# A change to a kernel

A Trainium2 kernel in raw Bass. Each change is traced through the code before it is run; then its result is given, and at the end why.

## The inputs

From the reference program:

~~~python
kernel_name = 'mk_seq_postln_d1_jaxref_r8_557d6e'
~~~

The reference program's inputs, by name, type and shape:

~~~text
L0_attn_x: float32 [8, 512, 128]
L0_attn_Wq: float32 [128, 128]
L0_attn_Wk: float32 [128, 64]
L0_attn_Wv: float32 [128, 64]
L0_attn_Wo: float32 [128, 128]
L0_attn_lambda_q1: float32 [4]
L0_attn_lambda_k1: float32 [4]
L0_attn_lambda_q2: float32 [4]
L0_attn_lambda_k2: float32 [4]
L0_attn_rms_w: float32 [8]
L0_ffn_router_w: float32 [128, 8]
L0_ffn_router_b: float32 [8]
L0_ffn_w1: float32 [8, 128, 1024]
L0_ffn_w2: float32 [8, 512, 128]
~~~

## The kernel

This version passes the check below. Parts that the changes do not touch are left out, as marked.

~~~python
import math
from contextlib import ExitStack
import numpy as np
import concourse.bass as bass
from concourse import mybir
F32 = mybir.dt.float32
BF16 = mybir.dt.bfloat16
U32 = mybir.dt.uint32
I32 = mybir.dt.int32
ALU = mybir.AluOpType
ACT = mybir.ActivationFunctionType
AX = mybir.AxisListType
B, T, E = 8, 512, 128
P = 128
H, KVH = 16, 8
HD = E // H // 2
NI = T // P
NX = 8
FFN = 512
NF = FFN // P
LAMBDA_INIT = 0.8 - 0.6 * math.exp(-0.3 * 12)
RMS_EPS, LN_EPS = 1e-6, 1e-5
MASKED = -1e30
BIG = 3e38
MINUS_ONES = float(np.uint32(0xBF80BF80).view(np.float32))
Q_PART = [0, 0, 0, 1, 1, 2]
K_PART = [0, 1, 2, 0, 1, 0]
TERMS = len(Q_PART)
L = 64
NB = T // L
KROWS = TERMS * HD
MAXROWS = 3
VW = 2 * HD + 1
SUPER = KVH // 2
NS = B * SUPER
CH = [0, 8, 1, 7, 2, 6, 3, 5, 4]
NC = len(CH)
NU = 2 * NC
LAG = 2
PHASES = NS + LAG
# ... lines 41 to 51 stand in the diff
NSLOT = B * T // SLOT + NX - 1
NTILE = B * T // P
PAD = T + SLOT
REGION = B * T + PAD
GROUP_BATCH = [B - 3, B - 2, B - 1]
FULL = [-((NX * (SLOT - 1) - T * (b + 1)) // SLOT) for b in GROUP_BATCH[:2]]
COUNT = [FULL[0], FULL[1] - FULL[0], NSLOT - FULL[1]]
FIRST = [0, FULL[0], FULL[1]]
BLOCKS = B * T // P + NX - 1 - 2 * FULL[1]
SHORT = 2 * COUNT[2] - BLOCKS
PAIRS = COUNT[2] - SHORT
ORDER = list(range(COUNT[2]))
COLUMN = list(range(FIRST[2])) + [FIRST[2] + i for i in ORDER]
WIDE = [2] * FIRST[2] + [2 if i < PAIRS else 1 for i in ORDER]
def before(j, steps):
    return sum(steps(i) for i in range(j))
def ln_before(j):
    return before(j, lambda i: 2 + 3 * WIDE[i])
def norm_before(j):
    return before(j, lambda i: WIDE[i])
def roots_before(j):
    return before(j, lambda i: 1 + WIDE[i])
def outs_before(j, par):
    return before(j, lambda i: 16 * WIDE[i] if i % 2 == par else 0)
SORTED_ROWS = NX * REGION + PAD
RING = 4
# ... lines 78 to 95 stand in the diff
    for b in range(B - 1):
        for name, (lag, first, steps) in JOBS.items():
            if b == B - 3 and name == "place":
                first = 8
            if b == B - 2 and name in JOBS_SHORT:
                lag, first = JOBS_SHORT[name]
                if (SUPER * b + lag, first) == (g, u):
                    for k in range(steps):
                        yield name, b, k
            else:
                k = (g - SUPER * b - lag) * NU + u - first
                if 0 <= k < steps:
                    yield name, b, k
def chain_at(name, g, t):
    for b in range(B - 1):
        lag, slot = {B - 3: CHAIN_GROUP, B - 2: CHAIN_SHORT}.get(b, CHAIN)[name]
        if (SUPER * b + lag, slot) == (g, t):
            return b
    return None
def uses(g, t):
    found = []
    for slot, name, lag in PAIR_USES:
        if slot == t and 0 <= g - lag < NS and (name, g - lag) not in TAIL_NO:
            found.append((name, g - lag))
    for slot, name, lag in BATCH_USES:
        b = (g - lag) // SUPER
        if slot == t and (g - lag) % SUPER == 0 and 1 <= b < B:
            found.append((name, b))
    for name in CHAIN_USES:
        b = chain_at(name, g, t)
# ... lines 126 to 128 left out
def rings():
    nat, st, nat_out, st_out = {}, {}, 0, 0
    nat_at, st_at = [], []
    for g in range(PHASES):
        for t in range(NC):
            if g < NS:
# ... lines 135 to 138 left out
            if 0 <= g - LAG < NS:
                for u in (2 * t, 2 * t + 1):
                    st["exp", g - LAG, u] = len(st_at)
# ... lines 142 to 155 left out
def build(nc, xT, x, wq, wv, wo, lam, rms, router_w, router_b, w12, c_rope, c_sign, c_ident, c_mask, c_tri, c_iota,
          c_rows, c_pad, out):
    with ExitStack() as ctx:
# ... lines 159 to 162 left out
        def sem(name):
            return ctx.enter_context(nc.semaphore(name))
        qk_parts = nc.dram_tensor("qk_parts", (B, 2, TERMS, HD // 2, 2, SUPER * 2, 4, T), BF16).ap()
        max_rows = nc.dram_tensor("max_rows", (NS, 2, 3, 2, 2, NB, L), BF16).ap()
# ... lines 167 to 183 left out
        lam_d = sb("lam_d", [P, 4])
# ... lines 185 to 191 left out
        xr = sb("xr", [P, 4, T])
        rot = sb("rot", [P, 2, T])
# ... lines 194 to 230 left out
        BT = [P, NI, NX]
        logit = sb("logit", BT)
        less = sb("less", BT)
        chance = sb("chance", BT)
# ... lines 235 to 284 left out
        xr_flat = xr[:, :, :].rearrange("p i t -> p (i t)")
        xs = xr_flat[:, 0:XS].rearrange("p (n a d) -> p n a d", n=RING, a=SLOT // P)
        xst = xr_flat[:, XS:XS + 2 * SLOT].rearrange("p (n t) -> p n t", n=2)
        w_slots = [wbuf[:, n, :] for n in range(RING)] + \
                  [work[:, 3 * FFN * n:3 * FFN * n + 3 * FFN] for n in range(WRING - RING)]
        sa = sb("sa", [P, NF, SLOT])
        u_s = sb("u_s", [P, 2, NF, SLOT])
        ymix, ynorm = (sb(name, [P, 2, SLOT // P, E]) for name in ("ymix", "ynorm"))
        bst2 = sb("bst2", [P, SLOT // P, 6])
        bag2 = sb("bag2", [P, 2, SLOT // P, 2])
        var2 = sb("var2", [P, 2, SLOT // P])
        rstd2 = sb("rstd2", [P, 2, SLOT // P])
        shift2 = sb("shift2", [P, 2, SLOT // P])
        banks = [bank(f"bank{i}") for i in range(8)]
        nat_b, st_b, pv_b = banks[0:3], banks[3:7], banks[7]
        s_wq = sem("s_wq")
        s_wv = sem("s_wv")
        s_bits = sem("s_bits")
        s_sign = sem("s_sign")
        s_rope = sem("s_rope")
        s_spread = sem("s_spread")
        s_early = sem("s_early")
        s_rows = sem("s_rows")
        s_const = sem("s_const")
        s_kminus = sem("s_kminus")
        s_xt = sem("s_xt")
        s_xn = sem("s_xn")
        s_half = sem("s_half")
        s_mzero = sem("s_mzero")
        s_vzero = sem("s_vzero")
        s_lam = sem("s_lam")
        s_lexp = sem("s_lexp")
# ... lines 317 to 323 stand in the diff
        s_vaug = sem("s_vaug")
        s_qd = [sem(f"s_qd{i}") for i in range(SUPER)]
        s_kd = [sem(f"s_kd{i}") for i in range(SUPER)]
        s_nat = sem("s_nat")
        s_nfree = sem("s_nfree")
        s_mt = sem("s_mt")
        s_msp = sem("s_msp")
        s_mw = sem("s_mw")
        s_mrow = [sem(f"s_mrow{i}") for i in range(SUPER)]
        s_st = sem("s_st")
        s_sfree = sem("s_sfree")
        s_pv = sem("s_pv")
        s_ot = sem("s_ot")
        s_low = sem("s_low")
        s_floor = sem("s_floor")
        s_post = sem("s_post")
        s_rstd = sem("s_rstd")
        s_ss = sem("s_ss")
        s_sum = sem("s_sum")
        s_newton = sem("s_newton")
        s_bn = sem("s_bn")
        s_x1 = sem("s_x1")
        s_tail = sem("s_tail")
        s_tfree = sem("s_tfree")
        s_zero = sem("s_zero")
        s_rt = sem("s_rt")
        s_rexp = sem("s_rexp")
        s_total = sem("s_total")
        s_pos = sem("s_pos")
        s_group = sem("s_group")
# ... lines 354 to 375 left out
        def wait(eng, s, n):
            if not isinstance(n, int) or n > 0:
                eng.wait_ge(s, n)
# ... lines 379 to 409 left out
        consts = [(ident[:, :], c_ident), (wo_s[:, :], wo),
# ... lines 411 to 418 left out
        def rotated(bn, a):
            return 6 * (bn - 1) + 3 * a
        def write_part(eng, bn, a, only, done=None):
            wait(eng, s_split[a], 4 * bn + PART_DONE[only])
            for term, part in TERMS_OF[a]:
                if part == only:
                    eng.dma_start(qk_parts[bn, a, term].rearrange("d f x w t -> (d f x w) t"),
                                  parts[:, a, part, :]).then_inc(done or s_written[a], 16)
        def write_parts(eng, bn, a):
            for part in range(len(PART_DONE)):
                write_part(eng, bn, a, part)
        def group_of(s, r):
            return L * (s % SUPER // 2) + L // 2 * r
        def load_rows(eng, dst, s, a, done):
            for r in range(2):
                lo = group_of(s, r)
                eng.dma_start(dst[lo:lo + KROWS, s % 2].rearrange("p v j t -> p (v j t)"),
                              qk_parts[s // SUPER, a, :, :, :, 2 * (s % SUPER) + r].rearrange("m d f w t -> (m d f) (w t)"))\
                    .then_inc(done, 16)
        STORED = 16 * TERMS
        EARLY = 16 * K_PART.count(0)
        def written(a, batches):
            return STORED * batches - (EARLY if a and batches else 0)
        LOADED = 16 * 2
        MAXED = 16 * 2
        @block.sync
        def _(sp):
            def max_out(s):
                wait(sp, s_sfree, ST_OUT[ST_NO["turn_max", s]])
                for j in range(2):
                    sp.dma_start(max_rows[s, :, :, :, j].rearrange("r k v q l -> (r k v) q l"),
                                 mturn[:, L * j:L * j + L]).then_inc(s_mw, 16)
            def max_in(s):
                wait(sp, s_mw, 32 * (s + 1))
                for r in range(2):
                    lo = group_of(s, r) + KROWS
                    sp.dma_start(qd[lo:lo + MAXROWS, s % 2].rearrange("p v j t -> p (v j t)"),
                                 max_rows[s, r].rearrange("k v j q l -> k (v j q l)")).then_inc(s_mrow[s % SUPER], 16)
            sp.dma_start(xt_s[:, :], xT[:, 0]).then_inc(s_xt, 16)
            def swap(bn, a):
# ... lines 459 to 465 stand in the diff
                    wait(sp, s_st, ST_NO["exp", s - SUPER, NU - 1] + 1)
                for a, dst, done in ((1, kd, s_kd), (0, qd, s_qd)):
                    if s or a:
                        wait(sp, s_written[a], written(a, b + 1))
                        load_rows(sp, dst, s, a, done[q])
            sp.dma_start(bits[:, :, :], c_mask).then_inc(s_bits, 16)
            write_parts(sp, 0, 0)
            write_part(sp, 0, 1, 2)
            sp.wait_ge(s_kminus, 1)
            sp.wait_ge(s_early, EARLY)
            operands(0)
            sp.wait_ge(s_first, 3)
            sp.dma_start(xt_s[:, :], xT[:, 1]).then_inc(s_xt, 16)
            for g in range(PHASES):
                if g == 2:
# ... lines 481 to 492 stand in the diff
                        write_parts(sp, batch_of(g, a - 3), a)
                b = batch_of(g, -2)
                if b and b + 1 < B:
                    wait(sp, s_sfree, ST_OUT[ST_NO["v", b]])
                    sp.dma_start(xt_s[:, :], xT[:, b + 1]).then_inc(s_xt, 16)
                for b in range(B - 1):
                    if g == SUPER * b + (CHAIN_SHORT if b == B - 2 else CHAIN)["wo"][0] + 1:
                        emptied(sp, "wo", b)
                        sp.dma_start(xn[:, :, :], x[(b + 1) * T:(b + 2) * T, :].rearrange("(i p) d -> p i d", p=P))\
                            .then_inc(s_xn, 16)
            def weights(j):
                if j in FIRST:
                    sp.wait_ge(s_es, FIRST.index(j) + 1)
                if j == RING:
                    sp.wait_ge(s_pv, NPV * NS)
                wait(sp, s_y, j - WRING + 1)
                c = COLUMN[j]
                row = sp.value_load(es_i[0:1, c:c + 1], min_val=0, max_val=(NX - 1) * P)
                sp.dma_start(w_slots[j % WRING], w12[bass.ds(row, P), :]).then_inc(s_wg[j % WRING], 16)
            AHEAD = {RING: list(range(RING, FIRST[2])), FIRST[2]: [FIRST[2]]}
            BEHIND, k = {}, FIRST[2] + 1
            for j in range(FIRST[2], NSLOT):
                BEHIND[j] = list(range(k, min(k + 1 + (j - FIRST[2]) % 2, NSLOT, j + WRING)))
                k += len(BEHIND[j])
            for j in range(RING):
                weights(j)
            wait(sp, s_rot, rotated(B, 0))
            for j in range(NSLOT):
                if j == RING:
                    sp.wait_ge(s_pad, 1)
# ... lines 523 to 545 left out
        def _(pe):
# ... lines 547 to 550 left out
            def mask(bk, lo, h, wide, table, first, step, cols, start):
                for c in range(2):
                    pe.matmul(bk[L * c:L * c + L, :].rearrange("p (n t) -> p n t", t=L)[:, first:first + step * (wide - 1) + 1:step, cols],
                              unit_h[lo:lo + L // 2, h, :], table[lo:lo + L // 2, h, 0:wide, cols],
                              start=start, stop=True, skip_group_check=not start)
            def nat_mask(s, u):
                i = CH[u // 2]
                bk, lo = nat_bank(s, u), group_of(s, u % 2)
                first, step, wide = (NB - 1 - i, i, 2) if 0 < i < NB else (NB - 1, 1, 1)
                mask(bk, lo, 0, wide, mask_h, first, step, slice(0, L), True)
                mask(bk, lo, 1, wide, mask_h, first, step, slice(L // 2, L), False)
            def nat_part(s, u, second):
                i = CH[u // 2]
                bk, lo, wa = nat_bank(s, u), group_of(s, u % 2), L * (NB - i)
                n, cols, keys = (i - 1, slice(wa, T), T - wa) if second else (NB - 1 - i, slice(0, wa), wa)
                for c in range(2):
                    m = pe.matmul(bk[L * c:L * c + L, cols], qd[lo:lo + KROWS, s % 2, second, c, L * n:L * n + L],
                                  kd[lo:lo + KROWS, s % 2, second, c, 0:keys],
                                  start=False, stop=True, skip_group_check=True)
                return m
            def st_mask(s, u):
                i = CH[u // 2]
                bk, lo = st_bank(s, u), group_of(s, 1 - u % 2)
                step, wide = (NB - i, 2) if 0 < i < NB else (NB, 1)
                mask(bk, lo, 1, wide, turned_h, 0, step, slice(0, L), True)
                mask(bk, lo, 0, wide, turned_h, 0, step, slice(0, L // 2), False)
            def st_part(s, u, second):
                i = CH[u // 2]
                bk, lo, wa = st_bank(s, u), group_of(s, 1 - u % 2), L * (NB - i)
                n, cols, queries = (NB - i, slice(wa, T), slice(wa, T)) if second else (i, slice(0, wa), slice(L * i, T))
                for c in range(2):
                    m = pe.matmul(bk[L * c:L * c + L, cols],
                                  kd[lo:lo + KROWS + MAXROWS, s % 2, second, c, L * n:L * n + L],
                                  qd[lo:lo + KROWS + MAXROWS, s % 2, second, c, queries],
                                  start=False, stop=True, skip_group_check=True)
                return m
            def scores(g, u):
                i = CH[u // 2]
                has_nat, has_st = g < NS, 0 <= g - LAG < NS
# ... lines 590 to 595 left out
                if has_st:
                    s = g - LAG
# ... lines 598 to 602 left out
                for second in order:
# ... lines 604 to 607 left out
                    if has_st:
                        m = st_part(g - LAG, u, second)
                        if second == order[-1]:
                            m.then_inc(s_st, 1)
            def pv(s, piece):
                kv, vb = 2 * (s % SUPER), (s // SUPER) % 2
                step, lo, hi = PIECES[piece]
                of = STEPS[step]
                wait(pe, s_sfree, ST_OUT[ST_NO["exp", s, 2 * max(of) + 1]])
                if piece == 0:
# ... lines 618 to 620 left out
                for v in range(2):
                    pos = of[v]
                    kb = CH[pos] if v == 0 else NB - CH[pos]
                    for r in range(2):
                        t = 2 * v + r
                        back = L * kb if v == 0 else 0
                        m = pe.matmul(pv_b[32 * t:32 * t + 32, lo:hi], v_aug[:, vb, kv + v, kb, :],
                                      prob[:, pos, r, lo - back:hi - back],
                                      start=piece == 0, stop=True, skip_group_check=True)
                m.then_inc(s_pv, 1)
            def project_first(a, bk):
                wait(pe, s_xr, 2)
                for c in range(4):
                    lo, f = 32 * c, c % 2
                    pe.matmul(bk[lo:lo + 32, :], wq_s[:, 2 * a, lo:lo + 32], xr[:, 2 * f, :], start=True, stop=False)
                wait(pe, s_xr, 4)
                wait(pe, s_sign, 16 + a + 1)
                for c in range(4):
                    lo, f = 32 * c, c % 2
                    m = pe.matmul(bk[lo:lo + 32, :], wq_s[:, 2 * a + 1, lo:lo + 32], xr[:, 2 * f + 1, :], start=False,
# ... lines 641 to 646 left out
            def use(name, n):
# ... lines 648 to 654 left out
                if name == "turn_max":
# ... lines 656 to 658 left out
                elif name == "turn_ot":
# ... lines 660 to 663 left out
                elif name == "turn_attn":
# ... lines 665 to 668 left out
                elif name == "wo":
                    pe.wait_ge(s_won, 1)
                    emptied(pe, "turn_attn", n)
# ... lines 672 to 674 left out
                elif name == "turn_x1":
# ... lines 676 to 678 left out
                elif name == "router":
                    emptied(pe, "turn_x1", n)
# ... lines 681 to 684 left out
                elif name == "rank":
# ... lines 686 to 721 left out
            for g in range(PHASES):
                for t in range(NC):
# ... lines 724 to 727 left out
                    if g < len(WARM):
                        warm(sum(WARM[g][t:t + 1]))
                    if 0 <= g - LAG < NS:
                        for piece in PV_AT.get(t, []):
                            pv(g - LAG, piece)
                    if 0 <= g - LAG - 1 < NS:
                        for piece in PV_TAIL_AT.get(t, []):
                            pv(g - LAG - 1, piece)
            def turn_x(j):
                k, n = j // RING, j % RING
                if j == 0:
                    wait(pe, s_sfree, ST_OUT[-1])
                wait(pe, s_xs[n], 16 * (k + 1))
                wait(pe, s_xst, j)
                for a in range(WIDE[j]):
                    m = pe.transpose(banks[4][:, a * P:(a + 1) * P], xs[:, n, a, 0:E], ident[:, :])
                m.then_inc(s_xturn, 1)
            def hidden(j, between=None):
                k, n = j // RING, j % RING
                if j == 0:
                    wait(pe, s_nfree, NAT_OUT[-1])
                wait(pe, s_xst, j + 1)
                wait(pe, s_wg[j % WRING], 16 * (j // WRING + 1))
                for f in range(NF):
                    wait(pe, s_u, NF * (j - 1) + f + 1)
                    for h in range(2):
                        m = pe.matmul(banks[f][:, h * SLOT:h * SLOT + P * WIDE[j]],
                                      w_slots[j % WRING][:, h * FFN + f * P:h * FFN + (f + 1) * P], xst[:, n % 2, 0:P * WIDE[j]],
                                      start=h == 0, stop=True, skip_group_check=h == 1)
                    m.then_inc(s_h, 1)
                    if between and between[0] == f:
                        use(between[1], B - 1)
            def down(j):
                n = j % RING
                wait(pe, s_u, NF * (j + 1))
                if j >= 2:
                    wait(pe, s_ln, ln_before(j - 2) + 1 + WIDE[j - 2])
                for a in range(WIDE[j]):
                    for f in range(NF):
                        m = pe.matmul(banks[5 + n % 2][:, a * P:(a + 1) * P],
                                      u_s[:, n % 2, f, a * P:(a + 1) * P],
# ... lines 769 to 775 stand in the diff
            hidden(0)
            turn_x(1)
            hidden(1)
            turn_x(2)
            down(0)
            use("turn_attn", B - 1)
            hidden(2, (0, "wo"))
            turn_x(3)
            down(1)
            use("turn_x1", B - 1)
            hidden(3, (0, "router"))
            use("rank", B - 1)
            turn_x(4)
            down(2)
            hidden(4)
            turn_x(5)
            down(3)
            hidden(5)
            turn_x(6)
            down(4)
            hidden(6)
            turn_x(7)
            down(5)
            for j in range(FIRST[2], NSLOT):
                hidden(j)
                if j + 1 < NSLOT:
                    turn_x(j + 1)
                down(j - 1)
            down(NSLOT - 1)
        @block.scalar
        def _(act):
# ... lines 807 to 810 left out
            def exp(s, u):
# ... lines 812 to 814 left out
                if s:
                    piece = max(n for n in range(NPV) if pos in STEPS[PIECES[n][0]])
                    wait(act, s_pv, NPV * (s - 1) + piece + 1)
                nc.scalar.activation(prob[:, pos, r, :], st_b[no % ST_RING][:, :], ACT.Exp,
                                     scale=HD ** -0.5).then_inc(s_sfree, 1)
            def take_v(src, bn, done):
                for j in range(2):
                    for h in range(2):
                        nc.scalar.activation(v_aug[L * j:L * j + L, bn % 2, :, h:NB:2, VW * j:VW * j + 2 * HD],
# ... lines 824 to 826 left out
            def take(name, n):
# ... lines 828 to 835 left out
                if name == "turn_max":
                    wait(act, s_mw, 32 * n)
                    dst, src = mturn[:, :], bk[0:96, 0:P // 2].bitcast(BF16)
                elif name == "turn_ot":
# ... lines 840 to 844 left out
                elif name == "turn_attn":
                    if n:
                        emptied(act, "wo", n - 1)
                    dst, src = dt_s[:, :], bk[:, :]
                elif name in "qk":
                    a = "qk".index(name)
                    wait(act, s_split[a], 4 * n)
                    dst, src = rot[:, a, :], bk[:, :]
                else:
                    if n:
                        emptied(act, "router", n - 1)
                    dst, src = x1t[:, :], bk[:, :]
                nc.scalar.activation(dst, src, ACT.Copy).then_inc(free, 1)
            def chances(b):
                wait(act, s_rt, RT_STEPS * b + 2)
                wait(act, s_rt, RT_STEPS * (b - 1) + 9)
                nc.scalar.activation(chance[:, :, :].rearrange("p i e -> p (i e)"),
                                     less[:, :, :].rearrange("p i e -> p (i e)"), ACT.Exp).then_inc(s_rexp, 1)
            def take_ot(s):
                wait(act, s_pv, NPV * (s + 1))
                nc.scalar.activation(ot[:, :], pv_b[:, :], ACT.Copy).then_inc(s_ot, 1)
            def part(a, k):
                if k == 0:
                    wait(act, s_first, a + 1)
                wait(act, s_split[a], 2 * k)
                nc.scalar.activation(parts[:, a, k, :], (banks[a][:, :], rest[:, a, :])[k], ACT.Copy)\
                    .then_inc(s_split[a], 1)
            for i in range(2):
                wait(act, s_spread, 4 + i + 1)
                nc.scalar.activation(rope[:, i, :], banks[ROPE_BANK[4 + i]][:, :], ACT.Copy).then_inc(s_rows, 1)
            for a in range(2):
                for k in range(2):
                    part(a, k)
            write_part(act, 0, 1, 1)
            act.wait_ge(s_first, 3)
            act.wait_ge(s_vzero, 3)
            take_v(banks[4], 0, s_vaug)
            wait(act, s_written[0], STORED)
            load_rows(act, qd, 0, 0, s_qd[0])
            act.wait_ge(s_qd[0], LOADED)
# ... lines 885 to 895 stand in the diff
                        exp(g - LAG, 2 * t + 1)
                    for name, n in uses(g, t):
                        take(name, n)
# ... lines 899 to 904 stand in the diff
                wait(act, s_outs[n % 2], outs_before(j, j % 2))
                for a in range(WIDE[j]):
                    nc.scalar.activation(ynorm[:, n % 2, a, :], ymix[:, n % 2, a, :], ACT.Identity,
                                         bias=shift2[:, n % 2, a:a + 1],
                                         scale=rstd2[:, n % 2, a:a + 1]).then_inc(s_norm, 1)
            def take_x(j):
                wait(act, s_xturn, j + 1)
                wait(act, s_h, NF * (j - 1))
                nc.scalar.copy(xst[:, j % 2, 0:P * WIDE[j]], banks[4][:, 0:P * WIDE[j]]).then_inc(s_xst, 1)
            def silu(j):
                for f in range(NF):
                    if (j, f) == (3, 2):
                        normalise(0)
                    if (j, f) == (3, NF - 1):
                        chances(B - 1)
                    wait(act, s_h, NF * j + f + 1)
                    wait(act, s_u, NF * (j - 1) + f + 1)
                    nc.scalar.activation(sa[:, f, 0:P * WIDE[j]], banks[f][:, 0:P * WIDE[j]], ACT.Silu).then_inc(s_silu, 1)
            take_ot(NS - 1)
            take("turn_ot", NS - 1)
            silu(0)
            take_x(1)
            silu(1)
            take_x(2)
            take("turn_attn", B - 1)
            silu(2)
            take_x(3)
            take("turn_x1", B - 1)
            silu(3)
            silu(4)
            take_x(5)
            normalise(1)
            silu(5)
            take_x(6)
            normalise(2)
            for j in range(6, 9):
                silu(j)
                normalise(j - 3)
            normalise(6)
            for j in range(9, NSLOT):
                silu(j)
                normalise(j - 2)
        @block.gpsimd
        def _(pool):
            pool.memset(half[:, :], -0.5).then_inc(s_half, 1)
            pool.memset(kd[:, :, :, :, :].rearrange("p n v j t -> p (n v j t)").bitcast(F32), MINUS_ONES)\
                .then_inc(s_kminus, 1)
            pool.memset(v_aug[:, :, :, :, :].rearrange("p b k n v -> p (b k n v)"), 0.0).then_inc(s_vzero, 1)
            for j in range(2):
                pool.wait_ge(s_vzero, j + 1)
                pool.memset(v_aug[L * j:L * j + L, :, :, :, VW * j + 2 * HD:VW * j + VW]
                            .rearrange("p b k n v -> p (b k n) v"), 1.0).then_inc(s_vzero, 1)
            def rotate(bn, a):
# ... lines 958 to 964 stand in the diff
            def split(bn, a, k):
                wait(pool, s_split[a], 4 * bn + k)
                if k == 0:
                    wait(pool, s_rot, rotated(bn, a) + 3)
                if k != 1:
                    wait(pool, s_written[a], written(a, bn))
                if a and k == 0 and bn == 1:
                    pool.wait_ge(s_early, EARLY)
                if k == 0:
                    m = nc.gpsimd.tensor_copy(parts[:, a, 0, :], rot[:, a, :])
                elif k == 1:
                    m = nc.gpsimd.tensor_tensor(rest[:, a, :], rot[:, a, :], parts[:, a, 0, :], ALU.subtract)
                elif k == 2:
                    m = nc.gpsimd.tensor_copy(parts[:, a, 1, :], rest[:, a, :])
                else:
                    m = nc.gpsimd.tensor_tensor(parts[:, a, 2, :], rest[:, a, :], parts[:, a, 1, :], ALU.subtract)
                m.then_inc(s_split[a], 1)
            def split_max(s):
                src = mt[:, s % 2, :, :, :].rearrange("p r v q -> p r (v q)")
                n = 4 * s
                wait(pool, s_mt, 2 * (s + 1))
                if s:
                    wait(pool, s_sfree, ST_OUT[ST_NO["turn_max", s - 1]])
                nc.gpsimd.tensor_copy(msplit[:, :, 0, :], src).then_inc(s_msp, 1)
                wait(pool, s_msp, n + 1)
                nc.gpsimd.tensor_tensor(mrest[:, :, :], src, msplit[:, :, 0, :], ALU.subtract).then_inc(s_msp, 1)
                wait(pool, s_msp, n + 2)
                nc.gpsimd.tensor_copy(msplit[:, :, 1, :], mrest[:, :, :]).then_inc(s_msp, 1)
                wait(pool, s_msp, n + 3)
                nc.gpsimd.tensor_tensor(msplit[:, :, 2, :], mrest[:, :, :], msplit[:, :, 1, :], ALU.subtract)\
# ... lines 995 to 998 left out
            def over_total(b):
                emptied(pool, "turn_ot", SUPER * b + SUPER - 1)
                if b == 0:
                    pool.wait_ge(s_lam, 3)
# ... lines 1003 to 1046 left out
            def rms_norm(b):
                wait(pool, s_newton, NEWTON * (b + 1))
                wait(pool, s_post, 4 * b + 3)
                if b:
                    wait(pool, s_sfree, ST_OUT[ST_NO["turn_attn", b - 1]])
# ... lines 1052 to 1067 left out
            def sort(b):
# ... lines 1069 to 1082 left out
            for g in range(PHASES):
                for t in range(NC):
                    if t == 0 and 0 <= g - 1 < NS:
# ... lines 1086 to 1109 left out
                    b = chain_at("norm", g, t)
                    if b is not None:
                        layer_norm(b)
                    b = chain_at("sort", g, t)
                    if b is not None:
                        sort(b)
# ... lines 1116 to 1139 left out
            sort(B - 1)
# ... lines 1141 to 1147 left out
                scatter(j - 1)
            scatter(LAST - 1)
            spread(NSLOT - 2)
            spread(NSLOT - 1)
            scatter(NSLOT - 2)
            scatter(NSLOT - 1)
        @block.vector
        def _(dve):
            V = nc.vector
            V.memset(cnt[:, 0, :], 0.0).then_inc(s_zero, 1)
            V.memset(last[:, NX:NX + 1], 0.0).then_inc(s_zero, 1)
            V.memset(row0[:, NX:NX + 1], float(NX * REGION)).then_inc(s_mzero, 1)
            V.memset(row02[:, :, NX:NX + 1], float(NX * REGION)).then_inc(s_mzero, 1)
            def first_rest(a, k):
                wait(dve, s_split[a], 2 * k + 1)
                src, dst = ((banks[a][:, :], rest[:, a, :]), (rest[:, a, :], parts[:, a, 2, :]))[k]
                V.tensor_tensor(dst, src, parts[:, a, k, :], ALU.subtract).then_inc(s_split[a], 1)
            dve.wait_ge(s_xt, 16)
            for a in range(2):
                for n in (2 * a, 2 * a + 1):
                    dve.wait_ge(s_spread, n + 1)
                    V.tensor_tensor(xr[:, ROPE_ORDER[n], :], xt_s[:, :], banks[ROPE_BANK[n]][:, :], ALU.mult)\
                        .then_inc(s_xr, 1)
                if a == 0:
                    dve.wait_ge(s_sign, 16)
                    dve.wait_ge(s_wq, 16)
                V.tensor_tensor(wq_s[:, 2 * a + 1, :], wq_s[:, 2 * a + 1, :], sign[:, :], ALU.mult)\
                    .then_inc(s_sign, 1)
            V.memset(mr[:, :, :, :, :].rearrange("p a r i n -> p (a r i n)"), -BIG).then_inc(s_mzero, 1)
            for a in range(2):
# ... lines 1178 to 1188 stand in the diff
                V.tensor_scalar(rms_c[:, :], rms_s[:, :], (1.0 - LAMBDA_INIT) * math.sqrt(2 * HD), None, ALU.mult)\
                    .then_inc(s_lam, 1)
                dve.wait_ge(s_lam, 4)
                V.tensor_scalar(wo_n[:, :], wo_s[:, :], rms_c[:, 0:1], None, ALU.mult).then_inc(s_won, 1)
                V.tensor_copy(x1_all[:, :, E + 1].bitcast(U32), io_token).then_inc(s_zero, 1)
            def first_guess(b, k):
                n = NEWTON * b
                if k == 0:
                    wait(dve, s_ss, b + 1)
                    wait(dve, s_newton, n)
                    V.tensor_scalar(nv[:, :], ss[:, :], -0.5, None, ALU.mult).then_inc(s_newton, 1)
                elif k == 1:
                    V.tensor_scalar(nint[:, :], ss[:, :].bitcast(I32), 1, None, ALU.logical_shift_right)\
                        .then_inc(s_newton, 1)
                else:
                    wait(dve, s_newton, n + 2)
                    V.tensor_scalar(rinv[:, :].bitcast(I32), nint[:, :], -1.0, float(0x5F3759DF), ALU.mult, ALU.add)\
                        .then_inc(s_newton, 1)
            def row_max(s, u):
                no, i = NAT_NO["max", s, u], CH[u // 2]
                if u < 2:
                    wait(dve, s_mt, 2 * (s - 1))
                wait(dve, s_nat, no + 1)
                V.tensor_reduce(mr[:, s % 2, u % 2, i, i:i + NB],
                                nat_b[no % NAT_RING][:, :].rearrange("p (n t) -> p n t", t=L), AX.X, ALU.max)\
                    .then_inc(s_nfree, 1)
            def pair_max(s):
                wait(dve, s_nfree, NAT_OUT[NAT_NO["max", s, NU - 1]])
                wait(dve, s_msp, 4 * (s - 2) + 2)
                V.tensor_reduce(mt[:, s % 2, :, 0, ::-1], mr[:, s % 2, :, 0:NB, 0:NB], AX.X, ALU.max).then_inc(s_mt, 1)
                V.tensor_reduce(mt[:, s % 2, :, 1, :], mr[:, s % 2, :, 1:NC, NB:2 * NB], AX.X, ALU.max).then_inc(s_mt, 1)
            def take(name, n):
# ... lines 1221 to 1224 left out
                if name == "wo":
# ... lines 1226 to 1229 left out
                elif name == "router":
# ... lines 1231 to 1238 left out
            def stats(b, k):
                if k < NI:
                    emptied(dve, "wo", b)
# ... lines 1242 to 1248 left out
            def choose(b, k):
                n, new = RT_STEPS * b, chosen[:, b % 2, :, :]
                wait(dve, s_rt, n + k)
                if k == 0:
                    emptied(dve, "router", b)
# ... lines 1254 to 1272 left out
            def chance_of(b, k):
                wait(dve, s_rt, RT_STEPS * b + 8 + k)
                if k == 0:
                    wait(dve, s_rexp, b + 1)
                    V.tensor_reduce(rsum[:, :], chance[:, :, :], AX.X, ALU.add).then_inc(s_rt, 1)
                else:
                    V.reciprocal(x1_all[:, NI * b:NI * b + NI, E], rsum[:, :]).then_inc(s_rt, 1)
            def place_of(b, k):
                wait(dve, s_rt, RT_STEPS * b + 10 + k)
                if k == 0:
                    emptied(dve, "rank", b)
# ... lines 1284 to 1291 left out
            def job(name, b, k):
                if name == "guess":
                    first_guess(b, k)
                elif name == "stats":
                    stats(b, k)
                elif name == "choose":
                    choose(b, k)
                elif name == "chance":
# ... lines 1300 to 1371 left out
                V.scalar_tensor_tensor(row02[:, 0, 0:NX], moved[:, :], -float(SLOT), io_region, ALU.mult, ALU.add)
                step(V.scalar_tensor_tensor(row02[:, 1, 0:NX], blocks[:, 0, :], float(SLOT), io_region, ALU.mult, ALU.add))
                step(V.tensor_tensor(drow2[:, :, :], row02[:, :, 1:NX + 1], row02[:, :, 0:NX], ALU.subtract))
                step(V.tensor_tensor(pm2[:, :, :, :], past2[:, :, :, :], over(drow2[:, :, :], by_slot, 2), ALU.mult))
                step(V.tensor_reduce(base2[:, :, :], pm2[:, :, :, :], AX.X, ALU.add))
                V.scalar_tensor_tensor(base_f[:, 0:n], base2[:, 0, :], row02[:, 0, 0:1], io_off[:, 0:n], ALU.add, ALU.add)
                step(V.tensor_scalar(sums2[:, 0:n], base2[:, 1, :], row02[:, 1, 0:1], float(NX * REGION), ALU.add, ALU.min))
                step(V.tensor_tensor(base_f[:, 0:n], base_f[:, 0:n], sums2[:, 0:n], ALU.min))
                V.tensor_copy(base_i[:, j0:j0 + n], base_f[:, 0:n]).then_inc(s_base, 1)
            def valid_rows():
                n = COUNT[2]
                per, lanes = [P, n, NX], [P, n, SLOT // P]
                step(V.tensor_tensor(last[:, 0:NX], io_region, total[:, 2, :], ALU.add))
                step(V.tensor_tensor(dlast[:, :], last[:, 1:NX + 1], last[:, 0:NX], ALU.subtract))
                step(V.tensor_tensor(pm[:, 0:n, :], past[:, 0:n, :], over(dlast[:, :], per, 1), ALU.mult))
                step(V.tensor_reduce(sums[:, 0:n], pm[:, 0:n, :], AX.X, ALU.add))
                step(V.scalar_tensor_tensor(sums2[:, 0:n], sums[:, 0:n], last[:, 0:1], base_f[:, 0:n],
                                            ALU.add, ALU.subtract))
                V.tensor_tensor(valid[:, :, :], over(io_lane, lanes, 1), over(sums2[:, 0:n], lanes, 2), ALU.is_lt)\
                    .then_inc(s_valid, 1)
            dve.wait_ge(s_mzero, 3)
            for g in range(PHASES):
                for u in range(NU):
                    if g < NS:
                        row_max(g, u)
                    if u % 2:
                        for name, n in uses(g, u // 2):
                            take(name, n)
                    for name, b, k in jobs_at(g, u):
                        job(name, b, k)
# ... lines 1402 to 1407 stand in the diff
            heads = at[:, :, :].rearrange("p (n j) v -> p n j v", j=2)
            per_head = [P, NH, 2 * HD]
            def last_difference():
                emptied(dve, "turn_ot", NS - 1)
                wait(dve, s_post, 4 * b7)
                V.tensor_tensor(heads[:, :, 0, :], values[:, :, 0, 0:2 * HD], over(values[:, :, 1, 2 * HD], per_head, 2),
                                ALU.mult).then_inc(s_low, 1)
                V.scalar_tensor_tensor(heads[:, :, 1, :], values[:, :, 1, 0:2 * HD], lam_n[:, 0:1],
                                       over(values[:, :, 0, 2 * HD], per_head, 2), ALU.mult, ALU.mult).then_inc(s_post, 1)
                wait(dve, s_floor, 3 * b7)
                V.tensor_tensor(both[:, :], values[:, :, 0, 2 * HD], values[:, :, 1, 2 * HD], ALU.mult)\
                    .then_inc(s_floor, 1)
                wait(dve, s_low, 2 * b7 + 1)
                wait(dve, s_post, 4 * b7 + 1)
                V.tensor_tensor(dif[:, :, :], heads[:, :, 0, :], heads[:, :, 1, :], ALU.add).then_inc(s_post, 1)
                wait(dve, s_floor, 3 * b7 + 1)
                V.scalar_tensor_tensor(floor[:, :], both[:, :], FLOOR, both[:, :], ALU.mult, ALU.mult)\
                    .then_inc(s_floor, 1)
                wait(dve, s_post, 4 * b7 + 2)
                V.tensor_tensor(sq[:, :, :], dif[:, :, :], dif[:, :, :], ALU.mult).then_inc(s_post, 1)
            def last_sum():
                wait(dve, s_post, 4 * b7 + 3)
                wait(dve, s_newton, NEWTON * b7)
                V.tensor_reduce(ss[:, :], sq[:, :, :], AX.X, ALU.add).then_inc(s_ss, 1)
            def last_rms():
                m = NEWTON * b7
                wait(dve, s_ss, B)
                wait(dve, s_floor, 3 * b7 + 2)
                V.scalar_tensor_tensor(ss[:, :], ss[:, :], 1.0, floor[:, :], ALU.mult, ALU.add).then_inc(s_ss, 1)
                wait(dve, s_ss, B + 1)
# ... lines 1438 to 1453 left out
                emptied(dve, "turn_attn", b7 - 1)
# ... lines 1455 to 1510 left out
            take("wo", b7)
            for k in range(JOBS["stats"][2]):
                stats(b7, k)
# ... lines 1514 to 1519 left out
            take("router", b7)
            for k in range(JOBS["choose"][2]):
                choose(b7, k)
            gate(3, (0, 1, 2))
            take_x(4)
            take("rank", b7)
            for k in range(JOBS["chance"][2]):
                chance_of(b7, k)
            for k in range(JOBS["place"][2]):
# ... lines 1529 to 1548 left out
def kernel(L0_attn_x, L0_attn_Wq, L0_attn_Wk, L0_attn_Wv, L0_attn_Wo, L0_attn_lambda_q1, L0_attn_lambda_k1,
# ... lines 1550 to 1574 left out
    before = (np.arange(P)[:, None] < np.arange(P)[None, :]).astype(f)
# ... lines 1576 to 1592 left out
    arrays = {
        "xT": x.T.reshape(P, B, T), "x": x, "wq": np.stack([Wq[:, q_col], Wq[:, q_swap], Wk[:, k_col], Wk[:, k_swap]], 1),
        "wv": np.asarray(L0_attn_Wv), "wo": np.asarray(L0_attn_Wo),
# ... lines 1596 to 1616 left out
~~~

## The check

Each version is built for the chip and then run in the instruction-level simulator with its race detector on. The run must end, and the outputs must be finite and agree with the reference within bounds. A version can fail by a data race, a semaphore race, a deadlock, NaN or inf, wrong values, a read of memory that it has not written, or a refusal by the build. The simulator fills memory that was never written with NaN and refuses most reads of bytes that still belong to an earlier tile.

## Change 1, to the kernel above

~~~diff
--- before.py
+++ after.py
@@ -41,11 +41,11 @@
 STEPS = [(0, 1), (2, 3), (3, 2), (4, 5), (5, 4), (6, 7), (7, 6), (8, 8)]
 PIECES = [(0, 0, 256), (0, 256, T), (2, 448, T), (1, 64, 288), (1, 288, T), (4, 384, T), (3, 128, T), (5, 192, T),
           (6, 320, T), (7, 256, T)]
-PV_AT = {3: [0], 5: [1, 2], 6: [3], 7: [4, 5], 8: [6]}
-PV_TAIL_AT = {0: [7], 1: [8, 9]}
+PV_AT = {4: [0], 6: [1, 2], 7: [3], 8: [4, 5]}
+PV_TAIL_AT = {0: [6], 1: [7], 2: [8, 9]}
 NPV = len(PIECES)
 WARM_WAIT = 46
-WARM = [[3, 3, 0, 3, 3, 3, 3, 3, 5], [3, 3, 0, 3, 3, 3, 3, 3, 3], [3, 3, 1]]
+WARM = [[3, 3, 3, 0, 3, 3, 3, 3, 5], [3, 3, 3, 0, 3, 3, 3, 3, 3], [3, 3, 2, 1]]
 NEWTON = 15
 FLOOR = 2 * HD * RMS_EPS
 SLOT = 256
@@ -78,18 +78,18 @@
 WRING = 10
 LAST = NSLOT - 2
 XW = E + 2
-PAIR_USES = [(2, "turn_max", 1), (4, "turn_ot", 3)]
-BATCH_USES = [(2, "q", -4), (2, "k", -3), (2, "v", -2)]
+PAIR_USES = [(4, "turn_max", 1), (5, "turn_ot", 3)]
+BATCH_USES = [(3, "q", -4), (3, "k", -3), (3, "v", -2)]
 FOR_DVE = ("wo", "router", "rank")
-CHAIN = {"turn_attn": (8, 6), "wo": (9, 6), "norm": (10, 1), "turn_x1": (10, 6), "router": (11, 2),
-         "chances": (11, 6), "rank": (12, 1), "sort": (12, 3)}
+CHAIN = {"turn_attn": (8, 5), "wo": (9, 5), "norm": (10, 1), "turn_x1": (10, 7), "router": (11, 3),
+         "chances": (11, 7), "rank": (12, 1), "sort": (12, 3)}
 CHAIN_SHORT = {"turn_attn": (8, 2), "wo": (8, 4), "norm": (8, 5), "turn_x1": (9, 1), "router": (9, 3),
                "chances": (9, 4), "rank": (9, 6), "sort": (9, 7)}
 CHAIN_USES = ["turn_attn", "wo", "turn_x1", "router", "rank"]
 TAIL = [("turn_ot", NS - 1)] + [(name, B - 1) for name in CHAIN_USES]
 TAIL_NO = {use: n for n, use in enumerate(TAIL)}
 CHAIN_GROUP = {**CHAIN, "rank": (12, 2), "sort": (12, 6)}
-JOBS = {"guess": (7, 8, 3), "stats": (9, 14, 6), "choose": (11, 6, 8), "chance": (12, 0, 2),
+JOBS = {"guess": (7, 8, 3), "stats": (9, 16, 6), "choose": (11, 8, 8), "chance": (12, 0, 2),
         "place": (12, 4, 3)}
 JOBS_SHORT = {"stats": (8, 9), "choose": (9, 7), "chance": (9, 12), "place": (9, 13)}
 def jobs_at(g, u):
@@ -317,7 +317,7 @@
         s_won = sem("s_won")
         s_first = sem("s_first")
         s_xr = sem("s_xr")
-        s_swap = sem("s_swap")
+        s_swap = [sem("s_swap_q"), sem("s_swap_k")]
         s_rot = sem("s_rot")
         s_split = [sem("s_split_q"), sem("s_split_k")]
         s_written = [sem("s_written_q"), sem("s_written_k")]
@@ -459,7 +459,7 @@
                 wait(sp, s_sfree, ST_OUT[ST_NO["qk"[a], bn]])
                 for half in range(2):
                     lo, other = P // 2 * half, P // 2 * (1 - half)
-                    sp.dma_start(xr[lo:lo + P // 2, 2 * a + 1, :], rot[other:other + P // 2, a, :]).then_inc(s_swap, 16)
+                    sp.dma_start(xr[lo:lo + P // 2, 2 * a + 1, :], rot[other:other + P // 2, a, :]).then_inc(s_swap[a], 16)
             def operands(s):
                 b, q = s // SUPER, s % SUPER
                 if s >= SUPER:
@@ -481,12 +481,11 @@
                     sp.dma_start(x_sorted[NX * REGION:SORTED_ROWS, :], c_pad).then_inc(s_spare, 16)
                 if g + 1 < NS:
                     operands(g + 1)
-                if 0 <= g - 1 < NS:
-                    max_out(g - 1)
                 for a in range(2):
                     if batch_of(g, a - 4):
                         swap(batch_of(g, a - 4), a)
                 if 0 <= g - 1 < NS:
+                    max_out(g - 1)
                     max_in(g - 1)
                 for a in range(2):
                     if batch_of(g, a - 3):
@@ -769,7 +768,7 @@
                                       w_slots[j % WRING][:, 2 * FFN + f * P:2 * FFN + (f + 1) * P],
                                       start=f == 0, stop=f == NF - 1)
                 m.then_inc(s_y, 1)
-            for piece in (7, 8, 9):
+            for piece in (6, 7, 8, 9):
                 pv(NS - 1, piece)
             use("turn_ot", NS - 1)
             turn_x(0)
@@ -885,11 +884,9 @@
             for dst, src in consts:
                 nc.scalar.dma_start(dst, src).then_inc(s_const, 16)
             nc.scalar.dma_start(xn[:, :, :], x[0:T, :].rearrange("(i p) d -> p i d", p=P)).then_inc(s_xn, 16)
-            act.wait_ge(s_lam, 2)
-            nc.scalar.activation(lam_d[:, 2:4], lam_d[:, 0:2], ACT.Exp).then_inc(s_lexp, 1)
             for g in range(PHASES):
                 for t in range(NC):
-                    if t == 2 and 0 <= g - LAG - 1 < NS:
+                    if t == 3 and 0 <= g - LAG - 1 < NS:
                         take_ot(g - LAG - 1)
                     if 0 <= g - LAG < NS:
                         exp(g - LAG, 2 * t)
@@ -899,6 +896,9 @@
                     b = chain_at("chances", g, t)
                     if b is not None:
                         chances(b)
+                if g == 0:
+                    act.wait_ge(s_lam, 2)
+                    nc.scalar.activation(lam_d[:, 2:4], lam_d[:, 0:2], ACT.Exp).then_inc(s_lexp, 1)
             def normalise(j):
                 n = j % RING
                 wait(act, s_rs2, roots_before(j + 1))
@@ -958,7 +958,7 @@
                 n = rotated(bn, a)
                 wait(pool, s_sfree, ST_OUT[ST_NO["qk"[a], bn]])
                 nc.gpsimd.tensor_tensor(xr[:, 2 * a, :], rot[:, a, :], rope[:, 0, :], ALU.mult).then_inc(s_rot, 1)
-                wait(pool, s_swap, 32 * (2 * (bn - 1) + a + 1))
+                wait(pool, s_swap[a], 32 * bn)
                 nc.gpsimd.tensor_tensor(xr[:, 2 * a + 1, :], xr[:, 2 * a + 1, :], rope[:, 1, :], ALU.mult).then_inc(s_rot, 1)
                 wait(pool, s_rot, n + 2)
                 nc.gpsimd.tensor_tensor(rot[:, a, :], xr[:, 2 * a, :], xr[:, 2 * a + 1, :], ALU.add).then_inc(s_rot, 1)
@@ -1178,11 +1178,12 @@
                 for k in range(2):
                     first_rest(a, k)
             NH = NI * KVH * 2
-            def head_constants():
+            def lambda_sums():
                 dve.wait_ge(s_const, ALL_CONST)
                 V.tensor_tensor(lam_p[:, :, :], lam_s[:, 0:4:2, :], lam_s[:, 1:4:2, :], ALU.mult).then_inc(s_lam, 1)
                 dve.wait_ge(s_lam, 1)
                 V.tensor_reduce(lam_d[:, 0:2], lam_p[:, :, :], AX.X, ALU.add).then_inc(s_lam, 1)
+            def head_constants():
                 dve.wait_ge(s_lexp, 1)
                 V.tensor_scalar(lam_n[:, :], lam_d[:, 3:4], lam_d[:, 2:3], -LAMBDA_INIT, ALU.subtract, ALU.add)\
                     .then_inc(s_lam, 1)
@@ -1402,6 +1403,8 @@
                 if g < NS:
                     pair_max(g)
                 if g == 0:
+                    lambda_sums()
+                if g == 1:
                     head_constants()
             b7 = B - 1
             values = on_s[:, :, :, :, :].rearrange("p i k r (j v) -> p (i k r) j v", v=VW)
~~~

### Trace

1. Hunks in order.
- `PV_AT`, `PV_TAIL_AT`, `WARM`: when PE runs the ten `pv` pieces into `pv_b`, and the warm-up counts per slot.
- `PAIR_USES`, `BATCH_USES`, `CHAIN`, `JOBS`: slots of `turn_max`, `turn_ot`, q, k, v, `turn_attn`, `wo`, `turn_x1`, `router`, `chances`; start steps of `stats` and `choose`.
- `s_swap` becomes a two-element list; `swap` increments `s_swap[a]`.
- SP: `max_out(g - 1)` moves behind the swaps, in front of `max_in`.
- PE tail: `pv(NS - 1, piece)` for 6 to 9.
- ACT: the `lam_d` Exp moves from before the phases to the end of phase 0; `take_ot` moves from slot 2 to 3.
- Pool: `rotate` waits `s_swap[a]` at `32 * bn`.
- DVE: `head_constants` splits into `lambda_sums` (end of g=0) and `head_constants` (end of g=1).

2. Does each pair still run pieces 0 to 9 once, in order? For s, phase s+2 runs 0 at slot 4, 1 and 2 at 6, 3 at 7, 4 and 5 at 8; phase s+3 runs 6 at slot 0, 7 at 1, 8 and 9 at 2. Piece 0 of s+1 is at slot 4 of phase s+3, behind all ten. NS=32 and PHASES=34, so s=31 runs 0 to 5 in phase 33 and has no phase 34; `for piece in (6, 7, 8, 9)` supplies the rest. `s_pv` reaches 10*(s+1), as `take_ot` expects.

3. Does each piece find its `prob`? Each waits `ST_OUT[ST_NO["exp", s, 2 * max(of) + 1]]`. Largest positions for pieces 0 to 9: 1, 1, 3, 3, 3, 5, 5, 7, 7, 8. Their slots in phase s+2 are 4, 6, 6, 7, 8, 8, and the tail pieces run a phase later. Every awaited exp belongs to scores PE has already issued, so no piece waits on PE's own later work.

4. Can the reverse wait close a cycle? `exp(s, u)` waits for the last piece of s-1 that reads its position: piece 1 for pos 0 and 1, piece 4 for 2 and 3, piece 6 for 4 and 5, piece 8 for 6 and 7, piece 9 for 8. At phase s+2, pieces 1 and 4 ran in the previous phase (slots 6, 8); piece 6 runs at slot 0, 8 and 9 at slot 2. With four `st_b` banks PE can be about two slots ahead of ACT. For pos 4, PE needs only slot 0; for pos 6 and 8 only slot 2, whose scores reuse banks of slot 0, freed by exps waiting on piece 1. No cycle.

5. `take_ot(g - LAG - 1)` stands at ACT slot 3, before the exps there. It needs piece 9, issued at PE slot 2. PE reaches slot 2 with only earlier exps. Piece 0 of the next pair at PE slot 4 clears `pv_b`; its extra wait is in the left-out lines under `if piece == 0:`. If that waits for the copy, ACT gives it at slot 3, ahead of slot 4. `turn_ot` with lag 3 at slot 5 uses s=g-3, the pair copied at slot 3. Is `ot` overwritten while `turn_ot(s-1)` still reads it? That transpose precedes piece 9 of s in PE order, and the Trainium skill's TensorE page has matmuls complete in program order, so the `s_pv` wait covers it.

6. `WARM`: the third row now covers slots 0 to 3 of phase 2. The target bank of `warm` is left out. If it is `pv_b`, the last warm-up is at slot 3, while the first piece 0 (start flag, s=0) is at slot 4: the same margin as the old slots 2 and 3. Rows 0 and 1 move their zero to slot 3, where q and k now run.

7. Do the new slots keep the bank ring consistent? PE, ACT and DVE all draw from `uses(g, t)`, and `rings` derives the counts, so order agrees if it uses the same tables. Phase 1: k at slot 3, `turn_max(0)` at slot 4. Phase 4b+8 with b=1, g=12: q of batch 4 at 3, `turn_max(11)` at 4, `turn_ot(9)` then `turn_attn(1)` at 5. Phase 32: `turn_attn(6)` at 2, `turn_max(31)` and `wo(6)` at 4, `turn_ot(29)` at 5. One list gives one order.

8. SP: could `swap` in front of `max_out` hang? At g=4 it waits for q batch 2, taken at ACT slot 3; `turn_max(3)` is at slot 4. Taking q at batch n waits `s_split[0]` at 4n, the previous batch's split, several phases back. Its split depends on writes SP issued in earlier phases. `max_out` then waits the later event, and `max_in` waits `s_mw`; ACT's next `turn_max` waits `32 * n`, supplied by that `max_out`. The reorder follows the slot order, so this closes.

9. Swap semaphores: `swap(1, 0)` posts two DMAs, 32 on `s_swap[0]`; batch 7 ends at 224 = 32*7. K is the same. The next swap of the same `a` waits for a `rot` copy that follows `s_split[a]` of the previous batch, thus after `rotate` consumed the earlier 32. Old q and k increments shared one count; now neither can fill the other's. The DMA page's requirement of the full 16 per DMA holds: 32 needs both halves. The printed uses of `s_swap` are all converted.

10. Lambda: `lambda_sums` gives `s_lam` 1 and 2 at the end of DVE phase 0. ACT reads `lam_d[:, 0:2]` after `wait_ge(s_lam, 2)` at its own phase 0 end and posts `s_lexp`. Does DVE phase 0 need anything ACT does after that? It needs PE natural scores and `ALL_CONST`, whose DMAs ACT issues before the loop. At g=1 DVE waits `s_lexp`, which needs only its own phase 0. A stall of ACT there delays k of batch 1, not DVE's phase 0. No cycle.

11. Later readers: `over_total(0)` waits `s_lam` 3 after `turn_ot(3)` at g=6; `wo` waits `s_won` and starts at g=9; the `x1_all` column is written at g=1, before batch 0 statistics. `s_lam` still counts 1, 2, 3, 4 in one engine's order, with `lam_n` and `rms_c` on the same semaphore.

12. Chain jobs: `wo` slot 5 is taken by DVE at u=11 and `stats` starts at u=16, ending at u=3 of the next phase. Pool's `norm` at slot 1 of that phase may wait for it; DVE's u=3 needs only PE slot 1, and `split_max` for that phase stands at t=0, ahead of the norm. `turn_x1` at slot 7 follows. `router` slot 3 is taken at u=7, `choose` occupies u=8 to 15; `chances` at slot 7 needs `choose` step 2 (u=9), and `chance` starts at u=0 of the next phase. For b=5 `choose` is at g=31 and `place` at g=32, u=8 to 10; b=6 `choose` starts at g=33, u=7. `s_rt` order is kept.

13. `turn_x1(n)` on ACT waits `router(n-1)`: phase 4n+10 against 4n+7, and 33 against 31 for n=6. `turn_attn(6)` at g=32 needs `wo(5)` at g=29. The `xt_s` reload waits v's evacuation at slot 3, and q of the next batch comes two phases later.

14. No fault follows from the printed lines. The riskiest access is piece 0 clearing `pv_b` at slot 4 after `take_ot` moved to slot 3; PE order and slot 3 before slot 4 leave room, while its explicit wait is left out. `exp` reuse of `prob` closes on `wait(act, s_pv, NPV * (s - 1) + piece + 1)`. Some risk remains in Pool's left-out slot placement. The forecast is a pass.

Verdict before the run: it passes the check (chance of passing: 86 in 100).

### Result

The version passed the check.

## Why change 1 passed

A near version failed with a semaphore race:

~~~text
SemaphoreRace: SP (I-88) increments semaphore 120:s_swap from 32 to 48 and is not ordered after Pool (I-16981)'s wait for it >= 32, which can be met by SP (I-79) (incremented it to 16), SP (I-80) (incremented it to 32) and also by SP (I-80) (incremented it to 32) and this update: on hardware the wait may pass after either.
~~~

From that version to this one:

~~~diff
--- before.py
+++ after.py
@@ -318,5 +318,5 @@
         s_first = sem("s_first")
         s_xr = sem("s_xr")
-        s_swap = sem("s_swap")
+        s_swap = [sem("s_swap_q"), sem("s_swap_k")]
         s_rot = sem("s_rot")
         s_split = [sem("s_split_q"), sem("s_split_k")]
@@ -460,5 +460,5 @@
                 for half in range(2):
                     lo, other = P // 2 * half, P // 2 * (1 - half)
-                    sp.dma_start(xr[lo:lo + P // 2, 2 * a + 1, :], rot[other:other + P // 2, a, :]).then_inc(s_swap, 16)
+                    sp.dma_start(xr[lo:lo + P // 2, 2 * a + 1, :], rot[other:other + P // 2, a, :]).then_inc(s_swap[a], 16)
             def operands(s):
                 b, q = s // SUPER, s % SUPER
@@ -959,5 +959,5 @@
                 wait(pool, s_sfree, ST_OUT[ST_NO["qk"[a], bn]])
                 nc.gpsimd.tensor_tensor(xr[:, 2 * a, :], rot[:, a, :], rope[:, 0, :], ALU.mult).then_inc(s_rot, 1)
-                wait(pool, s_swap, 32 * (2 * (bn - 1) + a + 1))
+                wait(pool, s_swap[a], 32 * bn)
                 nc.gpsimd.tensor_tensor(xr[:, 2 * a + 1, :], xr[:, 2 * a + 1, :], rope[:, 1, :], ALU.mult).then_inc(s_rot, 1)
                 wait(pool, s_rot, n + 2)
~~~

The change puts `swap` in front of `max_out(g - 1)` on SP, and that move could most easily have broken it. The q swap of batch 1 is in phase 0 and the k swap in phase 1. In the kernel before, `max_out(0)` stood between them and waited for `turn_max`. That wait likely followed Pool's q rotation, because Pool must run `split_max(0)` first, but Pool's placement is left out.

The near version's message shows the danger. SP I-79 and I-80, likely the two q halves, bring the single `s_swap` to 32. Pool waits for 32, which is `32 * (2 * (bn - 1) + a + 1)` at bn=1, a=0. I-88, likely the first k half, raises it to 48 with nothing ordering it after that wait or after both increments the wait counts. By the message, I-80 and I-88 alone could meet the wait. The DMA page has the same rule: two DMAs in flight on one semaphore can fill each other's count.

Here `then_inc(s_swap[a], 16)` and `wait(pool, s_swap[a], 32 * bn)` keep the counts apart. The next swap of the same `a` waits for its evacuation, which waits `wait(act, s_split[a], 4 * n)`. That needs Pool's split of the previous batch, which comes after Pool's swap wait.

On a chip. No chip run of this version is shown, and a pass in the simulator leaves that open.

The trace in hindsight. The forecast was right. Step 9 decided it: q and k no longer share a count, and the next swap of one `a` follows `s_split[a]` of the batch before; 7 batches of 32 give 224.

Step 8 tested the SP move only for a hang and did not see that `max_out` had likely ordered the k swap after Pool's wait. Step 14 therefore named `pv_b` as the riskiest place, while the near run shows `s_swap`.

Steps 5, 6 and 12 rest partly on left-out lines: the wait under `if piece == 0:`, the `warm` bank and Pool's slots. For the simulator, the pass settles those doubts in this version.

To carry over. When a DMA is moved ahead of a wait on its issuing queue, check whether that wait also ordered its increment after another engine's wait on a shared semaphore, or after the increments which that other wait counts; if so, and if nothing else gives either order, one remedy is to give each stream its own semaphore, with its own reuse ordered.
